# Decoder layer: gated convolution scan, slot attention with GRU, expert feed-forward

A Trainium2 kernel in raw Bass, and a series of changes to it. Each change is traced through the code, then its result is given.

The kernel runs three stages in sequence over B = 4 sequences of tokens with D = 256. The first projects the input, applies a five-tap convolution, a gate and a linear scan, projects back and normalises, saving `x1` to DRAM and splitting it into `slots`; the second refines the slots by three rounds of attention and GRU updates. The third goes through 8 groups of four 128-token tiles: it adds the slots to `x1`, normalises, routes each token to an expert, combines and normalises again. Most matrix operands are split into a high and a low part and multiplied in three passes. Each engine has its own instruction stream, and only semaphore counts, many of them computed from the sequence or tile number, order one engine's work against another's.

## The inputs

The reference program's inputs, by name, type and shape:

~~~text
x: float32 [4, 1024, 256]
ctx_1024: float32 [4, 64, 256]
L0_attn_W_in: float32 [512, 256]
L0_attn_conv_w: float32 [256, 1, 5]
L0_attn_conv_b: float32 [256]
L0_attn_a_param: float32 [256]
L0_attn_W_out: float32 [256, 256]
L0_attn_ln_w: float32 [256]
L0_attn_ln_b: float32 [256]
L0_xattn_Wq: float32 [256, 256]
L0_xattn_Wk: float32 [256, 256]
L0_xattn_Wv: float32 [256, 256]
L0_xattn_gru_wih: float32 [768, 256]
L0_xattn_gru_whh: float32 [768, 256]
L0_xattn_gru_bih: float32 [768]
L0_xattn_gru_bhh: float32 [768]
L0_xattn_slot_norm_w: float32 [256]
L0_xattn_input_norm_w: float32 [256]
L0_ffn_gate_w: float32 [8, 256]
L0_ffn_expert_w: float32 [8, 256, 256]
~~~

## The kernel

This version passes the check below. Parts that the changes do not touch are left out, as marked.

~~~python
from contextlib import ExitStack
import concourse.bass as bass
from concourse import mybir
ALU = mybir.AluOpType
ACT = mybir.ActivationFunctionType
F32 = mybir.dt.float32
F32R = mybir.dt.float32r
I32 = mybir.dt.int32
AX_X = mybir.AxisListType.X
P = 128
BANK = 512
EPS_LN = 1e-5
EPS_RMS = 1e-6
EPS_ATTN = 1e-6
B = 4
ITERS = 3
RSQRT_SEED = 0x5F3759DF
PASSES = ((0, 0), (1, 0), (0, 1))
def decoder_layer(nc, x, xT, ctxT, vecs, w_inT, w_outT, wq, wkT, wvT, wihT, whhT, gateT, expertT,
                  lnw, lnb, ident_in, order_in, out, x1_dram):
    TOK, D = x.shape
    M = ctxT.shape[1] // B
    T = TOK // B
    C = D // P
    J = T // BANK
    TJ = BANK // P
    NT = T // P
    G3 = wihT.shape[1]
    E = gateT.shape[1]
    K = 5
    HALO = K // 2
    V_CB, V_A, V_SN, V_IN, V_BIH, V_BHH = K, K + 1, K + 2, K + 3, K + 4, K + 7
    NV = K + 10
    STEPS = ITERS * B
    U = J * C
    SCALE = float(D) ** -0.5
    assert C == 2 and J == 2 and TJ == 4 and 2 * M == P and vecs.shape[2] == NV
    x_v = x.rearrange("(b t p) d -> p b t d", b=B, p=P)
    x1_v = x1_dram.rearrange("(b t p) d -> p b t d", b=B, p=P)
    out_v = out.rearrange("(b t p) d -> p b t d", b=B, p=P)
    xT_v = xT.rearrange("(c p) (b t) -> p c b t", p=P, b=B)
    def chunks(w):
        return w.rearrange("(c p) n -> p c n", p=P)
    root = ExitStack()
    with root:
        def space(stack):
            def sb(name, shape, dt=F32):
                return stack.enter_context(nc.sbuf_tensor(name, shape, dt))
            return sb
        def sem(name):
            return root.enter_context(nc.semaphore(name))
        sb = space(root)
        psum = root.enter_context(nc.psum_tensor("psum", [P, 8, BANK], F32))
# ... lines 54 to 61 left out
        epsc = sb("epsc", [P, 2])
        consts_in, consts_set = sem("consts_in"), sem("consts_set")
        s_hi, s_lo, sq_done, ssum_done = sem("s_hi"), sem("s_lo"), sem("sq_done"), sem("ssum_done")
        def col(c, i):
            return vec[:, c, i:i + 1]
        def rsqrt_steps(eng, link, v, y, t, eps):
            link(eng.tensor_scalar(v, v, eps, None, ALU.add))
# ... lines 69 to 74 left out
        RSQRT_OPS = 12
        class Chain:
            def __init__(self, eng, s, base):
                self.eng, self.s, self.n = eng, s, base
            def __call__(self, ins):
                ins.then_inc(self.s, 1)
                self.n = self.n + 1
                self.eng.wait_ge(self.s, self.n)
        w1_in, w1_hi, w1_lo = sem("w1_in"), sem("w1_hi"), sem("w1_lo")
        x_in, xt_in, x_hi, x_lo = sem("x_in"), sem("xt_in"), sem("x_hi"), sem("x_lo")
        gate_mm, val_mm, gate_ev, val_ev = sem("gate_mm"), sem("val_mm"), sem("gate_ev"), sem("val_ev")
        tap_act, tap_pool, conv = sem("tap_act"), sem("tap_pool"), sem("conv")
        gated, scanned, y_hi, y_lo = sem("gated"), sem("scanned"), sem("y_hi"), sem("y_lo")
        out_mm, res_done, xb_done = sem("out_mm"), sem("res_done"), sem("xb_done")
        ln_chain, x1_ready, x1_saved = sem("ln_chain"), sem("x1_ready"), sem("x1_saved")
        x1_T, x1_ev = sem("x1_T"), sem("x1_ev")
        p1 = ExitStack()
        sb1 = space(p1)
# ... lines 93 to 109 left out
        ln2 = sb1("ln2", [P, 2, TJ])
        acol = sb1("acol", [P, C])
        spare = sb1("spare", [P, 1])
        raw_wi = res[:].rearrange("p t d -> p (t d)").rearrange("p (c n) -> p c n", c=C)
        raw_wo = x1t[:, 0:C, :]
        GB, VB, OB, TB = 0, 2, 4, 6
        TAPS = K - 2
        def is_first(b):
            return isinstance(b, int) and b == 0
        with nc.Block() as block:
            @block.sync
            def _(sp):
                sp.dma_start(xF[:], xT_v[:, :, 0]).then_inc(x_in, 16)
                sp.dma_start(raw_wi, chunks(w_inT)).then_inc(w1_in, 16)
                sp.dma_start(raw_wo, chunks(w_outT)).then_inc(w1_in, 16)
                sp.dma_start(vec[:], vecs).then_inc(consts_in, 16)
                sp.dma_start(ident[:], ident_in).then_inc(consts_in, 16)
                sp.dma_start(order[:], order_in).then_inc(consts_in, 16)
                sp.dma_start(lw[:], lnw.partition_broadcast(P)).then_inc(consts_in, 16)
                sp.dma_start(lb[:], lnb.partition_broadcast(P)).then_inc(consts_in, 16)
                sp.dma_start(xt[:], x_v[:, 0]).then_inc(xt_in, 16)
                def save_block(b, j):
                    sp.wait_ge(x1_ready, J * b + j + 1)
                    sp.dma_start(x1_v[:, b, j * TJ:(j + 1) * TJ], x1t[:]).then_inc(x1_saved, 16)
                def load(b):
                    sp.wait_ge(x_lo, b)
                    sp.dma_start(xF[:], xT_v[:, :, b]).then_inc(x_in, 16)
                    save_block(b - 1, 0)
                    save_block(b - 1, 1)
                    sp.dma_start(xt[:], x_v[:, b]).then_inc(xt_in, 16)
                load(1)
                with sp.Fori(2, B) as b:
                    load(b)
                save_block(B - 1, 0)
                save_block(B - 1, 1)
                sp.wait_ge(x1_saved, 16 * J * B)
            @block.scalar
            def _(act):
                def split_x(b):
                    act.wait_ge(x_in, 16 * b + 16)
                    if not is_first(b):
                        act.wait_ge(val_mm, J * C * b)
                    act.activation(xs[0][:], xF[:], ACT.Copy).then_inc(x_hi, 1)
                def values(b):
                    for c in range(C):
                        n = C * b + c
                        if not is_first(b):
                            act.wait_ge(y_lo, n - C + 1)
                            act.wait_ge(conv, TAPS * (n - C + 1))
                        for j in range(J):
                            act.wait_ge(gate_mm, J * n + j + 1)
                            act.activation(g[:, c, j * BANK:(j + 1) * BANK], psum[:, GB + j, :],
                                           ACT.Sigmoid).then_inc(gate_ev, 1)
                        for j in range(J):
                            act.wait_ge(val_mm, J * n + j + 1)
                            act.activation(val[:, c, HALO + j * BANK:HALO + (j + 1) * BANK],
                                           psum[:, VB + j, :], ACT.Copy).then_inc(val_ev, 1)
                        act.wait_ge(val_ev, J * n + J)
                        act.activation(cv[:, c, :], val[:, c, 0:T], ACT.Identity, bias=col(c, V_CB),
                                       scale=col(c, 0)).then_inc(tap_act, 1)
                        for j in range(J):
                            if not (is_first(b) and c == 0 and j == 0):
                                act.wait_ge(tap_pool, J * n + j)
                            act.activation(tap[:], val[:, c, K - 1 + j * BANK:K - 1 + (j + 1) * BANK],
                                           ACT.Copy, scale=col(c, K - 1)).then_inc(tap_act, 1)
                def split_y(b):
                    for c in range(C):
                        act.wait_ge(scanned, C * b + c + 1)
                        if not is_first(b):
                            act.wait_ge(out_mm, NT * b)
                        act.activation(ys[0][:, c, :], g[:, c, :], ACT.Copy).then_inc(y_hi, 1)
                def new_slots(b):
                    for j in range(J):
                        m = J * b + j
                        if not is_first(b):
                            act.wait_ge(s_lo, J * b)
                        for t in range(TJ):
                            i = NT * b + TJ * j + t
                            act.wait_ge(x1_T, i + 1)
                            act.activation(snew[:, j, :, t * P:(t + 1) * P],
                                           psum[:, TB + t % 2, 0:D].rearrange("p (c t) -> p c t", c=C),
                                           ACT.Copy).then_inc(x1_ev, 1)
                        act.wait_ge(x1_ev, NT * b + TJ * (j + 1))
                        act.activation(slots[0][:, :, b, j * BANK:(j + 1) * BANK], snew[:, j, :, :],
                                       ACT.Copy).then_inc(s_hi, 1)
                        if not (is_first(b) and j == 0):
                            act.wait_ge(ssum_done, m)
                        act.activation(sq[:], snew[:, j, :, :], ACT.Square).then_inc(sq_done, 1)
                act.wait_ge(w1_in, 32)
                act.activation(wi[0][:], raw_wi, ACT.Copy).then_inc(w1_hi, 1)
                act.activation(wo[0][:], raw_wo, ACT.Copy).then_inc(w1_hi, 1)
                act.wait_ge(consts_in, 80)
                act.activation(acol[:], vec[:, :, V_A], ACT.Tanh).then_inc(consts_set, 1)
                split_x(0)
                act.wait_ge(consts_set, 7)
                values(0)
                split_y(0)
                def step(b):
                    split_x(b)
                    values(b)
                    split_y(b)
                    new_slots(b - 1)
                step(1)
                with act.Fori(2, B) as b:
                    step(b)
                new_slots(B - 1)
            @block.gpsimd
            def _(pool):
                def split_x(b):
                    pool.wait_ge(x_hi, b + 1)
                    pool.tensor_tensor(xs[1][:], xF[:], xs[0][:].bitcast(F32), ALU.subtract).then_inc(x_lo, 1)
                def values(b):
                    for c in range(C):
                        for j in range(J):
                            n = C * b + c
                            pool.wait_ge(tap_act, (J + 1) * n + 2 + j)
                            part = cv[:, c, j * BANK:(j + 1) * BANK]
                            pool.tensor_tensor(part, part, tap[:], ALU.add).then_inc(tap_pool, 1)
                    for c in range(C):
                        pool.wait_ge(conv, TAPS * (C * b + c + 1))
                        pool.tensor_tensor(cv[:, c, :], cv[:, c, :], g[:, c, :], ALU.mult).then_inc(gated, 1)
                def split_y(b):
                    for c in range(C):
                        pool.wait_ge(y_hi, C * b + c + 1)
                        pool.tensor_tensor(ys[1][:, c, :], g[:, c, :], ys[0][:, c, :].bitcast(F32),
                                           ALU.subtract).then_inc(y_lo, 1)
                def add_bias(b):
                    for j in range(J):
                        pool.wait_ge(res_done, NT * b + TJ * (j + 1))
                        part = xt[:, j * TJ:(j + 1) * TJ, :]
                        bias = lb[:].rearrange("p (a d) -> p a d", a=1).broadcast_to([P, TJ, D])
                        pool.tensor_tensor(part, part, bias, ALU.add).then_inc(xb_done, 1)
                def new_slots(b):
                    for j in range(J):
                        m = J * b + j
                        pool.wait_ge(s_hi, m + 1)
                        cols = slice(j * BANK, (j + 1) * BANK)
                        pool.tensor_tensor(slots[1][:, :, b, cols], snew[:, j, :, :],
                                           slots[0][:, :, b, cols].bitcast(F32), ALU.subtract).then_inc(s_lo, 1)
                        pool.wait_ge(sq_done, m + 1)
                        pool.tensor_tensor(rstd[:, b, cols], sq[:, 0, :], sq[:, 1, :],
                                           ALU.add).then_inc(ssum_done, 1)
                pool.memset(mean_r[:].bitcast(F32), 1.0 / D).then_inc(consts_set, 1)
                pool.memset(ones_r[:].bitcast(F32), 1.0).then_inc(consts_set, 1)
                pool.memset(val[:, :, 0:HALO], 0.0).then_inc(consts_set, 1)
                pool.memset(val[:, :, HALO + T:], 0.0).then_inc(consts_set, 1)
                pool.memset(epsc[:, 0:1], EPS_RMS).then_inc(consts_set, 1)
                pool.memset(epsc[:, 1:2], EPS_ATTN).then_inc(consts_set, 1)
                split_x(0)
                values(0)
                split_y(0)
                def step(b):
                    split_x(b)
                    values(b)
                    add_bias(b - 1)
                    split_y(b)
                    new_slots(b - 1)
                step(1)
                with pool.Fori(2, B) as b:
                    step(b)
                add_bias(B - 1)
                new_slots(B - 1)
            @block.tensor
            def _(pe):
                def project(b):
                    pe.wait_ge(x_hi, b + 1)
                    pe.wait_ge(x_lo, b + 1)
                    for c in range(C):
                        n = C * b + c
                        for bank, done, free, at in ((GB, gate_mm, gate_ev, c * P), (VB, val_mm, val_ev, D + c * P)):
                            for j in range(J):
                                if not (is_first(b) and c == 0):
                                    pe.wait_ge(free, J * (n - 1) + j + 1)
                                todo = [(k, w, d) for k in range(C) for w, d in PASSES]
                                for i, (k, w, d) in enumerate(todo):
                                    last = pe.matmul(psum[:, bank + j, :], wi[w][:, k, at:at + P],
                                                     xs[d][:, k, j * BANK:(j + 1) * BANK],
                                                     start=i == 0, stop=i == len(todo) - 1)
                                last.then_inc(done, 1)
                def output(b):
                    pe.wait_ge(y_hi, C * b + C)
                    pe.wait_ge(y_lo, C * b + C)
                    for t in range(NT):
                        if not (is_first(b) and t < 2):
                            pe.wait_ge(res_done, NT * b + max(t - 1, 0))
                        todo = [(k, w, d) for k in range(C) for w, d in PASSES]
                        for i, (k, w, d) in enumerate(todo):
                            last = pe.matmul(psum[:, OB + t % 2, 0:D], ys[d][:, k, t * P:(t + 1) * P],
                                             wo[w][:, k, :], start=i == 0, stop=i == len(todo) - 1)
                        last.then_inc(out_mm, 1)
                    for j in range(J):
                        pe.wait_ge(x1_ready, J * b + j + 1)
                        for t in range(TJ):
                            i = TJ * j + t
                            if not (is_first(b) and i < 2):
                                pe.wait_ge(x1_ev, NT * b + max(i - 1, 0))
                            for c in range(C):
                                last = pe.transpose(psum[:, TB + t % 2, c * P:(c + 1) * P],
                                                    x1t[:, t, c * P:(c + 1) * P], ident[:])
                            last.then_inc(x1_T, 1)
                pe.wait_ge(consts_in, 80)
                pe.wait_ge(w1_hi, 2)
                pe.wait_ge(w1_lo, 2)
                project(0)
                project(1)
                output(0)
                with pe.Fori(2, B) as b:
                    project(b)
                    output(b - 1)
                output(B - 1)
            @block.vector
            def _(dve):
                def values(b):
                    for c in range(C):
                        n = C * b + c
                        dve.wait_ge(tap_pool, J * n + J)
                        for i, k in enumerate(range(1, K - 1)):
                            dve.scalar_tensor_tensor(out=cv[:, c, :], in0=val[:, c, k:k + T], scalar=col(c, k),
                                                     in1=cv[:, c, :], op0=ALU.mult, op1=ALU.add).then_inc(conv, 1)
                            if i < TAPS - 1:
                                dve.wait_ge(conv, TAPS * n + i + 1)
                    for c in range(C):
                        n = C * b + c
                        dve.wait_ge(gated, n + 1)
                        dve.tensor_tensor_scan(out=g[:, c, :], data0=acol[:, c:c + 1].broadcast_to([P, T]),
                                               data1=cv[:, c, :], initial=0.0, op0=ALU.mult,
                                               op1=ALU.add).then_inc(scanned, 1)
                def norms(b):
                    dve.wait_ge(xt_in, 16 * b + 16)
                    for j in range(J):
                        m = J * b + j
                        link = Chain(dve, ln_chain, m * (6 + 2 * RSQRT_OPS))
                        def stats():
# ... lines 343 to 349 left out
                            rsqrt_steps(dve, link, mv[:, :, 1], ln2[:, 0, :], ln2[:, 1, :], EPS_LN)
                        if not (is_first(b) and j == 0):
                            dve.wait_ge(x1_ready, m)
                        for t in range(TJ):
# ... lines 354 to 369 left out
                        stats()
                        if not (is_first(b) and j == 0):
                            dve.wait_ge(x1_T, TJ * m)
                            dve.wait_ge(x1_saved, 16 * m)
# ... lines 374 to 386 left out
                norms(0)
                with dve.Fori(2, B) as b:
                    values(b)
                    norms(b - 1)
                norms(B - 1)
        p1.close()
        ctx_in, w2_in = sem("ctx_in"), sem("w2_in")
        ctx_sq, ctx_ms, ctx_ln, ctx_rs, ctx_n = (
            sem("ctx_sq"), sem("ctx_ms"), sem("ctx_ln"), sem("ctx_rs"), sem("ctx_n"))
        k_mm, k_ev, v_mm, v_ev = sem("k_mm"), sem("k_ev"), sem("v_mm"), sem("v_ev")
        fold_mm, fold_ev, fold_hi, fold_lo = sem("fold_mm"), sem("fold_ev"), sem("fold_hi"), sem("fold_lo")
# ... lines 398 to 415 left out
        HG = G3 // 2
        mean_f = mean_r[:].bitcast(F32)
        with nc.Block() as block:
            @block.sync
            def _(sp):
                sp.dma_start(cx[:], chunks(ctxT)).then_inc(ctx_in, 16)
                sp.dma_start(whh_r[:], chunks(whhT)).then_inc(w2_in, 16)
                for w, src in ((wk_r, wkT), (wv_r, wvT), (wq_r, wq), (wih_r, wihT)):
                    sp.dma_start(w[:], chunks(src)).then_inc(ctx_in, 16)
            @block.scalar
            def _(act):
                act.wait_ge(ctx_in, 80)
                act.activation(cn[:], cx[:], ACT.Square).then_inc(ctx_sq, 1)
                act.wait_ge(ctx_ms, 1)
                act.activation(crs[:], psum[:, 0, 0:B * M], ACT.Ln, bias=epsc[:, 0:1]).then_inc(ctx_ln, 1)
                act.wait_ge(ctx_ln, 1)
                act.activation(crs[:], crs[:], ACT.Exp, scale=-0.5).then_inc(ctx_rs, 1)
                for c in range(C):
                    act.wait_ge(k_mm, c + 1)
                    act.activation(kT[:, c, :], psum[:, 1 + c, 0:B * M], ACT.Copy).then_inc(k_ev, 1)
                act.wait_ge(w2_in, 16)
                act.activation(wh[0][:], whh_r[:], ACT.Copy).then_inc(wh_hi, 1)
                for c in range(C):
                    act.wait_ge(fold_ev, c + 1)
                    for h in range(2):
                        act.activation(fold[0][:, c, :, h, :], fraw[:, c, :].rearrange("p (b m) -> p b m", b=B),
                                       ACT.Copy).then_inc(fold_hi, 1)
                for b in range(B):
                    for h in range(2):
                        i = 2 * b + h
                        act.wait_ge(vp_mm, i + 1)
                        act.activation(vp[0][:, b, h * HG:(h + 1) * HG], psum[:, 4 + i % 4, 0:HG],
                                       ACT.Copy).then_inc(vp_hi, 1)
# ... lines 449 to 512 left out
        score_mm, scaled, topped, exped, inverted = (
            sem("score_mm"), sem("scaled"), sem("topped"), sem("exped"), sem("inverted"))
        stack_hi, stack_lo, d_mm, d_ln, d_rd = sem("stack_hi"), sem("stack_lo"), sem("d_mm"), sem("d_ln"), sem("d_rd")
        attn_done, at_hi, at_lo = sem("attn_done"), sem("at_hi"), sem("at_lo")
        r_mm, hn_mm, xn_mm, z_mm = sem("r_mm"), sem("hn_mm"), sem("xn_mm"), sem("z_mm")
        r_act, z_act, n_act, t_dve, t2_dve = sem("r_act"), sem("z_act"), sem("n_act"), sem("t_dve"), sem("t2_dve")
        d_pool, e_dve, s_dve = sem("d_pool"), sem("e_dve"), sem("s_dve")
        ss_hi, ss_lo, ss_mm, ss_ln, rstd_done = (
            sem("ss_hi"), sem("ss_lo"), sem("ss_mm"), sem("ss_ln"), sem("rstd_done"))
        tmp = ExitStack()
        sb4 = space(tmp)
        rb, tb, nb, zb, db = (sb4(n, [P, C, BANK]) for n in ("rb", "tb", "nb", "zb", "db"))
        sc = sb4("sc", [P, T])
        stack = sb4("stack", [P, T], F32R)
        rd = sb4("rd", [P, T])
        an = sb4("an", [P, T])
        at = [sb4(f"at{i}", [P, T], F32R) for i in range(2)]
        ssp = [sb4("ss_hi_t", [P, T], F32R), sb4("ss_lo_t", [P, T], F32R)]
        sq2 = sb4("sq2", [P, J, C, BANK])
        small = sb4("small", [P, 4])
        LOW = slice(M, P)
        R_B, HN_B, XN_B, Z_B, S_B, Q_B = 0, 1, 2, 3, 4, 6
        def known(k):
            return isinstance(k, int)
        def blk(j):
            return slice(j * BANK, (j + 1) * BANK)
        with nc.Block() as block:
            @block.tensor
            def _(pe):
                def scores(k, b):
                    pe.wait_ge(s_hi, J * k + J)
                    pe.wait_ge(s_lo, J * k + J)
                    if not (known(k) and k == 0):
                        pe.wait_ge(d_ln, k)
                    for j in range(J):
# ... lines 548 to 557 left out
                def mean_squares(f):
                    pe.wait_ge(ss_lo, f + 1)
                    if not (known(f) and f == 0):
                        pe.wait_ge(ss_ln, f)
                    for j in range(J):
# ... lines 563 to 566 left out
                def unit(k, b, q):
                    j, c = q // C, q % C
                    u = U * k + q
                    first = known(k) and k == 0 and q == 0
                    def hidden(gate):
                        return [(wh[w][:, i, gate * D + c * P:gate * D + (c + 1) * P], slots[d][:, i, b, blk(j)])
                                for i in range(C) for w, d in PASSES]
                    def update(gate):
                        return [(vp[w][:, b, gate * D + c * P:gate * D + (c + 1) * P], at[b % 2][:, blk(j)])
                                for w in range(2)]
                    def run(bank, pairs, done, start=True, stop=True):
                        for i, (w, d) in enumerate(pairs):
                            last = pe.matmul(psum[:, bank, :], w, d, start=start and i == 0,
                                             stop=stop and i == len(pairs) - 1)
                        if stop:
                            last.then_inc(done, 1)
# ... lines 583 to 597 left out
                def step(k, b):
                    if not known(k) or k + 1 < STEPS:
                        scores(k + 1, (b + 1) % B)
                    unit(k, b, 0)
                    unit(k, b, 1)
                    if not known(k) or k + 1 < STEPS:
                        sums(k + 1)
                    unit(k, b, 2)
                    if not known(k) or k + 3 < STEPS:
                        mean_squares(k + 3)
                    unit(k, b, 3)
# ... lines 609 to 663 left out
                def step(k, b):
                    last = known(k) and k + 1 >= STEPS
                    r_gate(k, 0)
                    if not last:
                        exponentials(k + 1)
                    if not known(k) or k + 2 < STEPS:
                        rms(k + 2, (b + 2) % B)
                    nz_gates(k, 0)
                    if not known(k) or k + 3 < STEPS:
                        split_sums(k + 3, (b + 3) % B)
                    r_gate(k, 1)
                    nz_gates(k, 1)
                    if not last:
                        normaliser(k + 1)
                    r_gate(k, 2)
                    if not last:
                        attention_hi(k + 1, b + 1)
                    nz_gates(k, 2)
                    r_gate(k, 3)
                    finish(k, b, 0)
                    nz_gates(k, 3)
                    finish(k, b, 1)
# ... lines 686 to 720 left out
                def step(k, b):
                    for q in range(U):
                        difference(k, b, q)
                    for j in range(J):
                        finish(k, b, j)
# ... lines 726 to 733 left out
            def _(dve):
# ... lines 735 to 780 left out
                def step(k, b):
                    last = known(k) and k + 1 >= STEPS
                    if not last:
                        tops(k + 1, (b + 1) % B)
                    candidate(k, 0)
                    if not last:
                        weights(k + 1)
                    mix(k, 0)
                    if not known(k) or k + 3 < STEPS:
                        split_sums(k + 3, (b + 3) % B)
                    candidate(k, 1)
                    mix(k, 1)
                    if not last:
                        attention(k + 1)
                    candidate(k, 2)
                    if not last:
                        attention_lo(k + 1, b + 1)
                    mix(k, 2)
                    candidate(k, 3)
                    mix(k, 3)
# ... lines 801 to 806 left out
                for b in range(B):
                    step(b, b)
                with dve.Fori(1, ITERS - 1) as it:
                    for b in range(B):
                        step(B * it + b, b)
                for b in range(B):
                    step(B * (ITERS - 1) + b, b)
        tmp.close()
        p2.close()
        w3_in, w3_hi, w3_lo = sem("w3_in"), sem("w3_hi"), sem("w3_lo")
        x1_in3, u_done, u_T, w_done, front_chain, back_chain, x2_done = (
            sem("x1_in3"), sem("u_done"), sem("u_T"), sem("w_done"), sem("front_chain"), sem("back_chain"),
            sem("x2_done"))
        x2_T, x2_hi, x2_lo, g_mm, route, e_mm = (
            sem("x2_T"), sem("x2_hi"), sem("x2_lo"), sem("g_mm"), sem("route"), sem("e_mm"))
        acc, out_ready, out_saved = sem("acc"), sem("out_ready"), sem("out_saved")
        p3 = ExitStack()
        sb5 = space(p3)
        ew = [sb5(f"w_expert{i}", [P, C, E * D], F32R) for i in range(2)]
        gw = [sb5(f"w_gate{i}", [P, C, E], F32R) for i in range(2)]
        ew_raw = sb5("w_expert_raw", [P, C, E * D])
        gw_raw = sb5("w_gate_raw", [P, C, E])
        x1g = sb5("x1_group", [P, 2, TJ, D])
        ub = sb5("slots_group", [P, 2, C, BANK])
        wg = sb5("residual_group", [P, TJ, D])
        x2g = sb5("x2_group", [P, 2, TJ, D])
        x2s = [sb5(f"x2_fm{i}", [P, 2, C, P], F32R) for i in range(2)]
        yg = sb5("y_group", [P, TJ, D])
        og = sb5("out_group", [P, 2, TJ, D])
        st3 = sb5("st3", [P, TJ, 6])
        mv3 = sb5("mv3", [P, TJ, 2])
# ... lines 838 to 841 left out
        EP = E * D // BANK
        LN3_OPS = 2 + RSQRT_OPS
        T1, T2, EB = 0, 2, 4
        def group(b, j):
            if j + 1 < J:
                return b, j + 1
            return None if known(b) and b + 1 == B else (b + 1, 0)
        def nexttile(b, j, t):
            if t + 1 < TJ:
                return b, j, t + 1
            g_ = group(b, j)
            return g_ and (*g_, 0)
        def per_sequence(eng, step):
            step(0)
            with eng.Fori(1, B - 1) as b:
                step(b)
            step(B - 1)
        with nc.Block() as block:
            @block.sync
            def _(sp):
                def load(b, j):
                    sp.dma_start(x1g[:, j], x1_v[:, b, j * TJ:(j + 1) * TJ]).then_inc(x1_in3, 16)
                load(0, 0)
                sp.dma_start(gw_raw[:], chunks(gateT)).then_inc(w3_in, 16)
                sp.dma_start(ew_raw[:], chunks(expertT)).then_inc(w3_in, 16)
                def step(b):
                    for j in range(J):
                        i = J * b + j
                        g_ = group(b, j)
                        if g_:
                            sp.wait_ge(x1_in3, 16 * i + 16)
                            if not (known(b) and i == 0):
                                sp.wait_ge(w_done, TJ * i)
                            load(*g_)
                        sp.wait_ge(out_ready, i + 1)
                        sp.dma_start(out_v[:, b, j * TJ:(j + 1) * TJ], og[:, j]).then_inc(out_saved, 16)
                for b in range(B):
                    step(b)
                sp.wait_ge(out_saved, 16 * J * B)
            @block.gpsimd
            def _(pool):
                def step(b):
                    for j in range(J):
                        i = J * b + j
                        if not (known(b) and b == 0):
                            pool.wait_ge(u_T, TJ * (i - 1))
                        pool.tensor_tensor(ub[:, j], slots[0][:, :, b, blk(j)].bitcast(F32),
                                           slots[1][:, :, b, blk(j)].bitcast(F32), ALU.add).then_inc(u_done, 1)
                per_sequence(pool, step)
            @block.scalar
            def _(act):
                def split(b, j, t):
                    n = TJ * (J * b + j) + t
                    act.wait_ge(x2_T, n + 1)
                    if not (known(n) and n < 2):
                        act.wait_ge(e_mm, EP * (n - 1))
                    act.activation(x2s[0][:, t % 2], psum[:, T2 + t % 2, 0:D].rearrange("p (c t) -> p c t", c=C),
                                   ACT.Copy).then_inc(x2_hi, 1)
                act.wait_ge(w3_in, 32)
                act.activation(gw[0][:], gw_raw[:], ACT.Copy).then_inc(w3_hi, 1)
                act.activation(ew[0][:], ew_raw[:], ACT.Copy).then_inc(w3_hi, 1)
                split(0, 0, 0)
                def step(b):
                    for j in range(J):
                        for t in range(TJ):
                            nxt = nexttile(b, j, t)
                            if nxt:
                                split(*nxt)
                per_sequence(act, step)
            @block.tensor
            def _(pe):
                def slots_T(b, j, t):
                    i = J * b + j
                    n = TJ * i + t
                    if t == 0:
                        pe.wait_ge(u_done, i + 1)
                    if not (known(n) and n < 2):
                        pe.wait_ge(w_done, n - 1)
                    for c in range(C):
                        last = pe.transpose(psum[:, T1 + t % 2, c * P:(c + 1) * P], ub[:, j, c, t * P:(t + 1) * P],
                                            ident[:])
                    last.then_inc(u_T, 1)
                def x2_transpose(b, j, t):
                    i = J * b + j
                    n = TJ * i + t
                    if t == 0:
                        pe.wait_ge(x2_done, i + 1)
                    if not (known(n) and n < 2):
                        pe.wait_ge(x2_lo, n - 1)
                        pe.wait_ge(route, 4 * (n - 1))
# ... lines 932 to 943 left out
                def expert(b, j, t, pairs):
                    n = TJ * (J * b + j) + t
                    for p in pairs:
                        if not (known(n) and n == 0):
                            pe.wait_ge(acc, E * (n - 1) + 2 * p + 2)
                        todo = [(c, w, d) for c in range(C) for w, d in PASSES]
                        for i, (c, w, d) in enumerate(todo):
# ... lines 951 to 959 left out
                def step(b):
                    for j in range(J):
                        nxt = group(b, j)
                        for t in range(TJ):
                            if nxt and t < 2:
                                slots_T(*nxt, 2 * t)
                                slots_T(*nxt, 2 * t + 1)
                            tile = nexttile(b, j, t)
                            if tile:
                                x2_transpose(*tile)
                            expert(b, j, t, range(EP // 2))
                            if tile:
                                gate(*tile)
                            expert(b, j, t, range(EP // 2, EP))
                per_sequence(pe, step)
            @block.vector
            def _(dve):
                def residual(b, j, t):
                    i = J * b + j
                    n = TJ * i + t
                    if t == 0:
                        dve.wait_ge(x1_in3, 16 * i + 16)
                        if not (known(i) and i == 0):
                            dve.wait_ge(x2_done, i)
                    dve.wait_ge(u_T, n + 1)
                    dve.tensor_tensor(wg[:, t, :], psum[:, T1 + t % 2, 0:D], x1g[:, j, t, :],
                                      ALU.add).then_inc(w_done, 1)
                def statistics(link, src):
                    for t in range(TJ):
                        last = dve.bn_stats(st3[:, t, :], src[:, t, :])
                    link(last)
# ... lines 991 to 995 left out
                def front_statistics(b, j):
                    i = J * b + j
                    dve.wait_ge(w_done, TJ * i + TJ)
                    statistics(Chain(dve, front_chain, LN3_OPS * i), wg)
                def front_x2(b, j):
                    i = J * b + j
                    for t in range(TJ):
                        last = dve.tensor_scalar(x2g[:, j, t, :], wg[:, t, :], mv3[:, t, 0:1], ln3[:, 0, t:t + 1],
                                                 ALU.subtract, ALU.mult)
                    last.then_inc(x2_done, 1)
                def split(b, j, t):
                    n = TJ * (J * b + j) + t
# ... lines 1008 to 1012 left out
                    link = Chain(dve, route, 4 * n)
                    s, v = sel[:, t % 2], mx[:, t % 2]
                    scores = psum[:, T2 + t % 2, D:D + E]
                    dve.wait_ge(g_mm, n + 1)
                    link(dve.reduce_max(v[:, 0:1], scores, AX_X))
                    link(dve.scalar_tensor_tensor(out=s[:, 0, :], in0=scores, scalar=v[:, 0:1], in1=order[:],
                                                  op0=ALU.is_ge, op1=ALU.mult))
                    link(dve.reduce_max(v[:, 1:2], s[:, 0, :], AX_X))
                    link(dve.tensor_scalar(s[:, 1, :], s[:, 0, :], v[:, 1:2], None, ALU.is_equal))
                def combine(b, j, t):
                    n = TJ * (J * b + j) + t
                    for e in range(E):
                        dve.wait_ge(e_mm, EP * n + e // 2 + 1)
                        if e:
                            dve.wait_ge(acc, E * n + e)
                        dve.scalar_tensor_tensor(
                            out=yg[:, t, :], in0=psum[:, EB + e // 2, (e % 2) * D:(e % 2 + 1) * D],
                            scalar=sel[:, t % 2, 1, e:e + 1], in1=yg[:, t, :] if e else x2g[:, j, t, :],
                            op0=ALU.mult, op1=ALU.add).then_inc(acc, 1)
                def back(b, j):
                    i = J * b + j
                    dve.wait_ge(acc, E * TJ * (i + 1))
                    statistics(Chain(dve, back_chain, LN3_OPS * i), yg)
                    if not (known(b) and b == 0):
                        dve.wait_ge(out_saved, 16 * (i - 1))
                    for t in range(TJ):
                        last = dve.tensor_scalar(og[:, j, t, :], yg[:, t, :], mv3[:, t, 0:1], ln3[:, 0, t:t + 1],
                                                 ALU.subtract, ALU.mult)
                    last.then_inc(out_ready, 1)
                dve.wait_ge(w3_hi, 1)
                dve.tensor_tensor(gw[1][:], gw_raw[:], gw[0][:].bitcast(F32), ALU.subtract).then_inc(w3_lo, 1)
                dve.wait_ge(w3_hi, 2)
                dve.tensor_tensor(ew[1][:], ew_raw[:], ew[0][:].bitcast(F32), ALU.subtract).then_inc(w3_lo, 1)
                for t in range(TJ):
# ... lines 1047 to 1051 left out
                def step(b):
                    for j in range(J):
                        nxt = group(b, j)
                        for t in range(TJ):
                            if nxt and t < 2:
                                residual(*nxt, 2 * t)
                                residual(*nxt, 2 * t + 1)
                            if nxt and t == 2:
                                front_statistics(*nxt)
                                front_x2(*nxt)
                            tile = nexttile(b, j, t)
                            if tile:
                                split(*tile)
                                choose(*tile)
                            combine(b, j, t)
                        back(b, j)
                per_sequence(dve, step)
        p3.close()
_NAMES = ['x', 'xT', 'ctxT', 'vecs', 'w_inT', 'w_outT', 'wq', 'wkT', 'wvT', 'wihT', 'whhT', 'gateT', 'expertT',
          'lnw', 'lnb', 'ident', 'order']
def kernel(x, ctx_1024, L0_attn_W_in, L0_attn_conv_w, L0_attn_conv_b, L0_attn_a_param, L0_attn_W_out, L0_attn_ln_w,
           L0_attn_ln_b, L0_xattn_Wq, L0_xattn_Wk, L0_xattn_Wv, L0_xattn_gru_wih, L0_xattn_gru_whh,
           L0_xattn_gru_bih, L0_xattn_gru_bhh, L0_xattn_slot_norm_w, L0_xattn_input_norm_w, L0_ffn_gate_w,
           L0_ffn_expert_w):
    import numpy as np
    import concourse.bacc as bacc
    from concourse import mybir
    from concourse.bass_utils import run_bass_kernel_spmd
# ... lines 1080 to 1082 left out
    vecs = np.concatenate(
# ... lines 1084 to 1086 left out
        axis=1).reshape(2, 128, -1).transpose(1, 0, 2)
    experts = np.asarray(L0_ffn_expert_w)
    n_exp = experts.shape[0]
    arrays = {
        'x': rows, 'xT': rows.T, 'ctxT': ctx_.reshape(-1, d).T, 'vecs': vecs,
# ... lines 1092 to 1094 left out
        'gateT': np.asarray(L0_ffn_gate_w).T,
        'expertT': experts.transpose(2, 0, 1).reshape(d, -1),
        'lnw': np.asarray(L0_attn_ln_w), 'lnb': np.asarray(L0_attn_ln_b),
        'ident': np.eye(128, dtype=np.float32),
        'order': np.tile(np.arange(n_exp, 0, -1, dtype=np.float32), (128, 1)),
# ... lines 1100 to 1102 left out
    for name in _NAMES:
        a = np.ascontiguousarray(arrays[name])
        maps[f"in_{name}"] = a
        args.append(nc.dram_tensor(f"in_{name}", a.shape, mybir.dt.from_np(a.dtype), kind="ExternalInput").ap())
    out = nc.dram_tensor("out_0", rows.shape, mybir.dt.float32, kind="ExternalOutput").ap()
    x1 = nc.dram_tensor("x1_scratch", rows.shape, mybir.dt.float32, kind="Internal").ap()
    decoder_layer(nc, *args, out, x1)
    r = run_bass_kernel_spmd(nc, [maps], core_ids=[0])
    return r.results[0]["out_0"].reshape(x_.shape)
~~~

## The check

Each version is built for the chip and then run in the instruction-level simulator with its race detector on. The run must end, and the outputs must be finite and agree with the reference within bounds. A version can fail by a data race (a PSUM bank conflict among them), a semaphore race, a deadlock, NaN or inf, wrong values, a read of memory that it has not written, or a refusal by the build. The simulator fills memory that was never written with NaN and refuses most reads of bytes that still belong to an earlier tile.

## Change 1, to the kernel above

~~~diff
--- before.py
+++ after.py
@@ -1019,9 +1019,11 @@
                                                   op0=ALU.is_ge, op1=ALU.mult))
                     link(dve.reduce_max(v[:, 1:2], s[:, 0, :], AX_X))
                     link(dve.tensor_scalar(s[:, 1, :], s[:, 0, :], v[:, 1:2], None, ALU.is_equal))
-                def combine(b, j, t):
+                def combine(b, j, t, experts):
                     n = TJ * (J * b + j) + t
-                    for e in range(E):
+                    if t == 0 and 0 in experts and not (known(n) and n == 0):
+                        dve.wait_ge(out_ready, J * b + j)
+                    for e in experts:
                         dve.wait_ge(e_mm, EP * n + e // 2 + 1)
                         if e:
                             dve.wait_ge(acc, E * n + e)
@@ -1062,8 +1064,10 @@
                             tile = nexttile(b, j, t)
                             if tile:
                                 split(*tile)
+                            combine(b, j, t, range(E // 2))
+                            if tile:
                                 choose(*tile)
-                            combine(b, j, t)
+                            combine(b, j, t, range(E // 2, E))
                         back(b, j)
                 per_sequence(dve, step)
         p3.close()
~~~

The change splits each tile's `combine` into two halves of the experts around the next tile's `choose`, and adds a wait on `out_ready` before a group's first expert. Two things are to be checked: whether `back` has finished reading `yg` before the next group's `combine` writes it, and whether `choose`, waiting on `g_mm` between the halves, still fits the order in which `expert` and `gate` are issued.

`combine` writes `yg[:, t, :]`, and `back` reads the four tiles in four `tensor_scalar`, the last carrying `then_inc(out_ready, 1)`. After `back` of group i - 1 the count is i, and the new line waits for `J * b + j`, which is i. VectorE's queue is strict FIFO, so the last reader's increment stands for the three before it. `back` is earlier on that queue, so the wait can be met. It is skipped only at n = 0, before any read.

With D = 256, EP is E / 2. For tile n the tensor engine issues pairs 0 to EP / 2 - 1, then `gate` for tile n + 1, then the other pairs. The first E / 2 experts need `e_mm` up to EP * n + EP / 2, all issued ahead of `gate`. `x2_transpose` for tile n + 1 asks `route` for only 4n, already posted. `choose` writes the other half of `sel`, last read by tile n - 1; expert 1 of tile n has waited for `acc` at E * n + 1, behind those reads. Both halves fit.

Verdict: it passes the check.

Result: the version passed the check.

## Change 2, to the kernel above

~~~diff
--- before.py
+++ after.py
@@ -131,15 +131,12 @@
                 def save_block(b, j):
                     sp.wait_ge(x1_ready, J * b + j + 1)
                     sp.dma_start(x1_v[:, b, j * TJ:(j + 1) * TJ], x1t[:]).then_inc(x1_saved, 16)
-                def load(b):
+                with sp.Fori(1, B) as b:
                     sp.wait_ge(x_lo, b)
                     sp.dma_start(xF[:], xT_v[:, :, b]).then_inc(x_in, 16)
                     save_block(b - 1, 0)
                     save_block(b - 1, 1)
                     sp.dma_start(xt[:], x_v[:, b]).then_inc(xt_in, 16)
-                load(1)
-                with sp.Fori(2, B) as b:
-                    load(b)
                 save_block(B - 1, 0)
                 save_block(B - 1, 1)
                 sp.wait_ge(x1_saved, 16 * J * B)
@@ -204,14 +201,11 @@
                 act.wait_ge(consts_set, 7)
                 values(0)
                 split_y(0)
-                def step(b):
+                with act.Fori(1, B) as b:
                     split_x(b)
                     values(b)
                     split_y(b)
                     new_slots(b - 1)
-                step(1)
-                with act.Fori(2, B) as b:
-                    step(b)
                 new_slots(B - 1)
             @block.gpsimd
             def _(pool):
@@ -258,15 +252,12 @@
                 split_x(0)
                 values(0)
                 split_y(0)
-                def step(b):
+                with pool.Fori(1, B) as b:
                     split_x(b)
                     values(b)
                     add_bias(b - 1)
                     split_y(b)
                     new_slots(b - 1)
-                step(1)
-                with pool.Fori(2, B) as b:
-                    step(b)
                 add_bias(B - 1)
                 new_slots(B - 1)
             @block.tensor
@@ -311,9 +302,7 @@
                 pe.wait_ge(w1_hi, 2)
                 pe.wait_ge(w1_lo, 2)
                 project(0)
-                project(1)
-                output(0)
-                with pe.Fori(2, B) as b:
+                with pe.Fori(1, B) as b:
                     project(b)
                     output(b - 1)
                 output(B - 1)
~~~

The change starts the first block's loops at 1 on the sync, scalar, gpsimd and tensor engines, replacing the peeled iteration, and leaves the vector engine's loop alone. Two things are to be checked: whether the waits formerly skipped through `is_first` can be met when `b - 1` is a loop value equal to 0, and whether each engine's order of work still matches the vector engine's `values` and `norms`.

`is_first` is true only for a Python integer 0, so `b - 1` inside a loop emits every guarded wait. In `new_slots` at 0, `act.wait_ge(s_lo, J * b)` asks for 0, and `act.wait_ge(ssum_done, m)` asks for 0 at j = 0 and for 1 at j = 1, where it was emitted before too. In `output`, `NT * b + max(t - 1, 0)` on `res_done` is 0 for t = 0 and 1, and the `x1_ev` wait is 0 for i = 0 and 1. A count of 0 is met at the start. The functions on gpsimd and sync hold no such guard, and with 1 as argument `is_first` was already false.

`Fori(1, B)` makes three trips where there were one peeled step and two trips. The tensor engine still issues `project(0)`, `project(1)`, `output(0)`, `project(2)`, `output(1)`; the scalar engine and gpsimd still end each step with `new_slots(b - 1)`, and sync still saves two blocks between its loads. Each queue keeps its sequence and its counts, so the unchanged `values` and `norms` meet the same increments.

Verdict: it passes the check.

Result: the version passed the check.

## Change 3, on top of change 1

~~~diff
--- before.py
+++ after.py
@@ -116,6 +116,8 @@
         TAPS = K - 2
         def is_first(b):
             return isinstance(b, int) and b == 0
+        def known(k):
+            return isinstance(k, int)
         with nc.Block() as block:
             @block.sync
             def _(sp):
@@ -131,15 +133,18 @@
                 def save_block(b, j):
                     sp.wait_ge(x1_ready, J * b + j + 1)
                     sp.dma_start(x1_v[:, b, j * TJ:(j + 1) * TJ], x1t[:]).then_inc(x1_saved, 16)
-                def load(b):
+                def load_fm(b):
                     sp.wait_ge(x_lo, b)
                     sp.dma_start(xF[:], xT_v[:, :, b]).then_inc(x_in, 16)
+                def load_tm(b):
                     save_block(b - 1, 0)
                     save_block(b - 1, 1)
                     sp.dma_start(xt[:], x_v[:, b]).then_inc(xt_in, 16)
-                load(1)
-                with sp.Fori(2, B) as b:
-                    load(b)
+                load_fm(1)
+                with sp.Fori(1, B - 1) as b:
+                    load_fm(b + 1)
+                    load_tm(b)
+                load_tm(B - 1)
                 save_block(B - 1, 0)
                 save_block(B - 1, 1)
                 sp.wait_ge(x1_saved, 16 * J * B)
@@ -203,15 +208,18 @@
                 split_x(0)
                 act.wait_ge(consts_set, 7)
                 values(0)
+                split_x(1)
                 split_y(0)
                 def step(b):
-                    split_x(b)
                     values(b)
+                    if not known(b) or b + 1 < B:
+                        split_x(b + 1)
                     split_y(b)
                     new_slots(b - 1)
                 step(1)
-                with act.Fori(2, B) as b:
+                with act.Fori(2, B - 1) as b:
                     step(b)
+                step(B - 1)
                 new_slots(B - 1)
             @block.gpsimd
             def _(pool):
@@ -257,16 +265,19 @@
                 pool.memset(epsc[:, 1:2], EPS_ATTN).then_inc(consts_set, 1)
                 split_x(0)
                 values(0)
+                split_x(1)
                 split_y(0)
                 def step(b):
-                    split_x(b)
                     values(b)
+                    if not known(b) or b + 1 < B:
+                        split_x(b + 1)
                     add_bias(b - 1)
                     split_y(b)
                     new_slots(b - 1)
                 step(1)
-                with pool.Fori(2, B) as b:
+                with pool.Fori(2, B - 1) as b:
                     step(b)
+                step(B - 1)
                 add_bias(B - 1)
                 new_slots(B - 1)
             @block.tensor
@@ -814,12 +825,14 @@
         tmp.close()
         p2.close()
         w3_in, w3_hi, w3_lo = sem("w3_in"), sem("w3_hi"), sem("w3_lo")
-        x1_in3, u_done, u_T, w_done, front_chain, back_chain, x2_done = (
-            sem("x1_in3"), sem("u_done"), sem("u_T"), sem("w_done"), sem("front_chain"), sem("back_chain"),
+        x1_in3 = [sem(f"x1_in3_{j}") for j in range(J)]
+        u_done, u_T, w_done, front_chain, back_chain, x2_done = (
+            sem("u_done"), sem("u_T"), sem("w_done"), sem("front_chain"), sem("back_chain"),
             sem("x2_done"))
         x2_T, x2_hi, x2_lo, g_mm, route, e_mm = (
             sem("x2_T"), sem("x2_hi"), sem("x2_lo"), sem("g_mm"), sem("route"), sem("e_mm"))
-        acc, out_ready, out_saved = sem("acc"), sem("out_ready"), sem("out_saved")
+        acc, out_ready = sem("acc"), sem("out_ready")
+        out_saved = [sem(f"out_saved_{j}") for j in range(J)]
         p3 = ExitStack()
         sb5 = space(p3)
         ew = [sb5(f"w_expert{i}", [P, C, E * D], F32R) for i in range(2)]
@@ -860,24 +873,23 @@
             @block.sync
             def _(sp):
                 def load(b, j):
-                    sp.dma_start(x1g[:, j], x1_v[:, b, j * TJ:(j + 1) * TJ]).then_inc(x1_in3, 16)
+                    sp.dma_start(x1g[:, j], x1_v[:, b, j * TJ:(j + 1) * TJ]).then_inc(x1_in3[j], 16)
                 load(0, 0)
+                load(0, 1)
                 sp.dma_start(gw_raw[:], chunks(gateT)).then_inc(w3_in, 16)
                 sp.dma_start(ew_raw[:], chunks(expertT)).then_inc(w3_in, 16)
                 def step(b):
                     for j in range(J):
                         i = J * b + j
-                        g_ = group(b, j)
-                        if g_:
-                            sp.wait_ge(x1_in3, 16 * i + 16)
-                            if not (known(b) and i == 0):
-                                sp.wait_ge(w_done, TJ * i)
-                            load(*g_)
+                        if b + 1 < B:
+                            sp.wait_ge(w_done, TJ * (i + 1))
+                            load(b + 1, j)
                         sp.wait_ge(out_ready, i + 1)
-                        sp.dma_start(out_v[:, b, j * TJ:(j + 1) * TJ], og[:, j]).then_inc(out_saved, 16)
+                        sp.dma_start(out_v[:, b, j * TJ:(j + 1) * TJ], og[:, j]).then_inc(out_saved[j], 16)
                 for b in range(B):
                     step(b)
-                sp.wait_ge(out_saved, 16 * J * B)
+                for j in range(J):
+                    sp.wait_ge(out_saved[j], 16 * B)
             @block.gpsimd
             def _(pool):
                 def step(b):
@@ -978,7 +990,7 @@
                     i = J * b + j
                     n = TJ * i + t
                     if t == 0:
-                        dve.wait_ge(x1_in3, 16 * i + 16)
+                        dve.wait_ge(x1_in3[j], 16 * b + 16)
                         if not (known(i) and i == 0):
                             dve.wait_ge(x2_done, i)
                     dve.wait_ge(u_T, n + 1)
@@ -1036,7 +1048,7 @@
                     dve.wait_ge(acc, E * TJ * (i + 1))
                     statistics(Chain(dve, back_chain, LN3_OPS * i), yg)
                     if not (known(b) and b == 0):
-                        dve.wait_ge(out_saved, 16 * (i - 1))
+                        dve.wait_ge(out_saved[j], 16 * b)
                     for t in range(TJ):
                         last = dve.tensor_scalar(og[:, j, t, :], yg[:, t, :], mv3[:, t, 0:1], ln3[:, 0, t:t + 1],
                                                  ALU.subtract, ALU.mult)
~~~

The change moves `split_x` and the `xF` load one sequence ahead, prefetches `x1g` further, and gives each slot its own `x1_in3` and `out_saved` semaphore. Two things are to be checked: whether every reader of `xF` and `xs` has finished before the earlier writes land, without a circular wait, and whether the `w_done`, `x1_in3[j]` and `out_saved[j]` counts protect each reuse of `x1g` and `og`.

`load_fm(b)` overwrites `xF` after `sp.wait_ge(x_lo, b)`. Gpsimd posts that count after its own read of `xF` and `xs[0]`, which waited for `x_hi`, so the scalar engine's read is over too. `split_x(b + 1)` waits for `val_mm` at 4(b + 1), which `values(b)` in front of it has already awaited; `project(b)` has then read `xs`. `load_fm(2)` waits only for gpsimd's early `split_x(1)`. `load_fm(3)` stands behind the two saves of sequence 0, which need `new_slots(0)` on the scalar engine, issued before its `split_x(3)`. No wait closes a circle.

Slot `x1g[:, j]` is read by four `residual` calls per group. Sync waits for `TJ * (i + 1)` on `w_done` before `load(b + 1, j)`, so group i has finished with it. The load for sequence b brings `x1_in3[j]` to 16b + 16, the value that `residual` awaits. Slot `og[:, j]` is rewritten by `back` after `out_saved[j]` reaches 16b, that is after all b earlier stores from that slot. The final waits of 64 match four stores each.

Verdict: it passes the check.

Result: the version passed the check.

## Change 4, on top of change 1

~~~diff
--- before.py
+++ after.py
@@ -116,6 +116,8 @@
         TAPS = K - 2
         def is_first(b):
             return isinstance(b, int) and b == 0
+        def known(k):
+            return isinstance(k, int)
         with nc.Block() as block:
             @block.sync
             def _(sp):
@@ -131,15 +133,18 @@
                 def save_block(b, j):
                     sp.wait_ge(x1_ready, J * b + j + 1)
                     sp.dma_start(x1_v[:, b, j * TJ:(j + 1) * TJ], x1t[:]).then_inc(x1_saved, 16)
-                def load(b):
+                def load_fm(b):
                     sp.wait_ge(x_lo, b)
                     sp.dma_start(xF[:], xT_v[:, :, b]).then_inc(x_in, 16)
+                def load_tm(b):
                     save_block(b - 1, 0)
                     save_block(b - 1, 1)
                     sp.dma_start(xt[:], x_v[:, b]).then_inc(xt_in, 16)
-                load(1)
-                with sp.Fori(2, B) as b:
-                    load(b)
+                load_fm(1)
+                with sp.Fori(1, B - 1) as b:
+                    load_fm(b + 1)
+                    load_tm(b)
+                load_tm(B - 1)
                 save_block(B - 1, 0)
                 save_block(B - 1, 1)
                 sp.wait_ge(x1_saved, 16 * J * B)
@@ -203,15 +208,18 @@
                 split_x(0)
                 act.wait_ge(consts_set, 7)
                 values(0)
+                split_x(1)
                 split_y(0)
                 def step(b):
-                    split_x(b)
                     values(b)
+                    if not known(b) or b + 1 < B:
+                        split_x(b + 1)
                     split_y(b)
                     new_slots(b - 1)
                 step(1)
-                with act.Fori(2, B) as b:
+                with act.Fori(2, B - 1) as b:
                     step(b)
+                step(B - 1)
                 new_slots(B - 1)
             @block.gpsimd
             def _(pool):
@@ -257,16 +265,19 @@
                 pool.memset(epsc[:, 1:2], EPS_ATTN).then_inc(consts_set, 1)
                 split_x(0)
                 values(0)
+                split_x(1)
                 split_y(0)
                 def step(b):
-                    split_x(b)
                     values(b)
+                    if not known(b) or b + 1 < B:
+                        split_x(b + 1)
                     add_bias(b - 1)
                     split_y(b)
                     new_slots(b - 1)
                 step(1)
-                with pool.Fori(2, B) as b:
+                with pool.Fori(2, B - 1) as b:
                     step(b)
+                step(B - 1)
                 add_bias(B - 1)
                 new_slots(B - 1)
             @block.tensor
@@ -1021,8 +1032,6 @@
                     link(dve.tensor_scalar(s[:, 1, :], s[:, 0, :], v[:, 1:2], None, ALU.is_equal))
                 def combine(b, j, t, experts):
                     n = TJ * (J * b + j) + t
-                    if t == 0 and 0 in experts and not (known(n) and n == 0):
-                        dve.wait_ge(out_ready, J * b + j)
                     for e in experts:
                         dve.wait_ge(e_mm, EP * n + e // 2 + 1)
                         if e:
~~~

The change moves `split_x` and the `xF` load one sequence ahead in the first block, and removes the `out_ready` wait from `combine`. Two things are to be checked: whether the remaining waits order `back`'s reads of `yg` before the next group's first `combine` write, and whether `xF` and `xs` are free of readers when the earlier load and `split_x(b + 1)` overwrite them.

`back(3, 0)`, group 6, reads `yg[:, 0, :]` in the first of four `tensor_scalar`; `out_ready` rises to 7 on the last. In groups 1 to 6 the first write follows `residual(*nxt, 0)`, whose `x1_in3` wait needs a load that sync issues behind the previous round's `sp.wait_ge(out_ready, i + 1)`. In group 7 `group(3, 1)` gives `None`, so no residual is issued. `combine` waits for `e_mm` at EP * 28 + 1, whose matmul needs `acc` at E * 27 + 2, from tile 27. `x2_transpose` of tile 29 needs `x2_lo` 28 and `route` 112, also posted before `back`. `choose` comes after the write. The write to `yg[:, 0, :]` races with that read.

The Trainium skill's VectorE page measures that one intervening operation removes even a read-after-write hazard. Three `tensor_scalar` intervene here, so a chip is unlikely to be harmed; the check's rule is broken.

`load_fm(b)` waits for `x_lo` b, after both readers of `xF`, and `split_x(b + 1)` for `val_mm` 4(b + 1), after `project(b)` read `xs`. That place holds.

Verdict: it fails with a data race.

Result: the version failed with a data race.

~~~text
RaceCondition: Single-core race (core 0)
WRITE(y_group) without proper synchronization with prior op READ(y_group) which is DVE instruction #1608, but this WRITE is only synchronized with DVE instructions through #1607.
Prior Instruction I-8212 : DVE TensorScalarPtr wait:S[out_saved]>=80 out=[dt.float32@out_group_set:[[2048, 128], [1, 256]]] in=[dt.float32@y_group_set:[[1024, 128], [1, 256]], dt.float32@mv3_set:[[8, 128], [1, 1]], dt.float32@ln3_set:[[8, 128], [1, 1]]] op0=AluOpType.subtract reverse0=False op1=AluOpType.mult reverse1=False apply_transpose=False is_tensor_scalar_addr=False is_scalar_tensor_tensor=False is_tensor_tensor_scan=False negate_second_output=False 
[cut]
~~~

## Change 5, on top of change 3

~~~diff
--- before.py
+++ after.py
@@ -265,19 +265,16 @@
                 pool.memset(epsc[:, 1:2], EPS_ATTN).then_inc(consts_set, 1)
                 split_x(0)
                 values(0)
-                split_x(1)
                 split_y(0)
                 def step(b):
+                    split_x(b)
                     values(b)
-                    if not known(b) or b + 1 < B:
-                        split_x(b + 1)
                     add_bias(b - 1)
                     split_y(b)
                     new_slots(b - 1)
                 step(1)
-                with pool.Fori(2, B - 1) as b:
+                with pool.Fori(2, B) as b:
                     step(b)
-                step(B - 1)
                 add_bias(B - 1)
                 new_slots(B - 1)
             @block.tensor
@@ -543,8 +540,6 @@
         small = sb4("small", [P, 4])
         LOW = slice(M, P)
         R_B, HN_B, XN_B, Z_B, S_B, Q_B = 0, 1, 2, 3, 4, 6
-        def known(k):
-            return isinstance(k, int)
         def blk(j):
             return slice(j * BANK, (j + 1) * BANK)
         with nc.Block() as block:
~~~

The change returns gpsimd's `split_x(b)` to the start of `step`, with the scalar engine's `split_x` and the sync engine's `load_fm` still one sequence ahead, and deletes the second `known`. Two things are to be checked: whether the waits on `x_hi`, `x_lo`, `x_in` and `y_hi` contain no cycle across engines, and whether gpsimd has read `xs[0]` and `xF` before either is overwritten.

Gpsimd now runs `split_y(0)` before `split_x(1)`. That `split_y` waits for `y_hi`, posted by the scalar engine's `split_y(0)` behind its own `split_x(1)`, which needs `x_in` at 32. `load_fm(1)` supplies it once `x_lo` is 1, from gpsimd's `split_x(0)`. In step b, the scalar engine's `split_x(b + 1)` needs `load_fm(b + 1)` and so `x_lo` at b + 1, which gpsimd posts first in that step, after `x_hi` b + 1 from the scalar engine's preceding step, or for b = 1 from the work ahead of `step(1)`. `load_fm(3)` also stands behind the saves of sequence 0; these need `new_slots(0)` on the scalar engine, issued ahead of its `split_x(3)`. Every chain leads to earlier work, so none closes.

Gpsimd's subtract reads `xF` and `xs[0]` and then posts `x_lo`. `load_fm(b + 1)` waits for `x_lo` at b + 1, so `xF` has been read. The scalar engine writes `xs[0]` for b + 1 only after `x_in` reaches 16(b + 1) + 16, which that load posts, so `xs[0]` has been read as well. Four splits still occur on each of the two engines.

Verdict: it passes the check.

Result: the version passed the check.
